# A change to a kernel

A Trainium2 kernel in raw Bass. Each change is traced through the code before it is run; then its result is given, and at the end why.

## The kernel

This version passes the check below.

~~~python
import concourse.bass as bass
from concourse import mybir
from contextlib import ExitStack
def dlrm_tower_kernel(nc, dense_ctx, ids, tables, w_top1, b_top1, w_top2, b_top2, w_top3, out):
    fp32 = mybir.dt.float32
    fp32r = mybir.dt.float32r
    i32 = mybir.dt.int32
    ALU = mybir.AluOpType
    ACT = mybir.ActivationFunctionType
    P = 128
    BATCH, NF = ids.shape
    D = tables[0].shape[1]
    NCTX = dense_ctx.shape[1]
    K1, H1 = w_top1.shape
    H2 = w_top2.shape[1]
    TILES = BATCH // P
    NPAIR = NF * (NF - 1) // 2
    NCOL = NPAIR + NCTX + 1
    assert D == P and K1 == NF * D + NCOL - 1 and H1 == 512 and BATCH % P == 0
    GF = 4
    GROUPS = [list(range(f, min(f + GF, NF))) for f in range(0, NF, GF)]
    NG = len(GROUPS)
    COL_CHUNKS = [(c, min(P, NCOL - c)) for c in range(0, NCOL, P)]
    NCC = len(COL_CHUNKS)
    FULL = NCOL // P
    REST = NCOL - FULL * P
    K2 = H1 // P
    PER = H1 // H2
    STAGES = 6
    Q = 32
    NJ = P // Q
    GE = NF + 1
    XW = 2 * GE
    QB = 2
    UNITS = Q // QB
    BANKS = 3
    ctx = ExitStack()
    with ctx:
        def sb(name, shape, dt=fp32):
            return ctx.enter_context(nc.sbuf_tensor(name, shape, dt))
        def ps(name, shape):
            return ctx.enter_context(nc.psum_tensor(name, shape, fp32))
        def sem(name):
            return ctx.enter_context(nc.semaphore(name))
        w_hi = sb("w_hi", [P, NF, H1], fp32r)
        w_lo = sb("w_lo", [P, NF, H1], fp32r)
        w_cols = sb("w_cols", [P, NCC, H1])
        w_2 = sb("w_2", [P, K2, H2])
        emb_x = sb("emb_x", [P, 2, P, Q], fp32r)
        emb = sb("emb", [P, NF * D])
        g_buf = sb("g_buf", [P, 2 * Q * XW])
        gram = sb("gram", [P, NF, NF])
        cols = sb("cols", [P, NCOL])
        ctx_rows = sb("ctx_rows", [P, TILES, NCTX])
        cols_t = sb("cols_t", [P, NCC * P])
        h1 = sb("h1", [P, H1])
        h1_t = sb("h1_t", [P, H1])
        h2 = sb("h2", [P, H2])
        b2_rows = sb("b2_rows", [P, H2])
        w3_rows = sb("w3_rows", [P, H2])
        ident = sb("ident", [P, P])
        idx = sb("idx", [P, TILES, NF], i32)
        y = sb("y", [P, TILES])
        g_raw = g_buf[:, 0:Q * XW].rearrange("p (q n) -> p q n", n=XW)
        g_turned = g_buf[:, Q * XW:2 * Q * XW].rearrange("p (n f) -> p n f", f=Q)
        stage = g_buf[:, 0:STAGES * H1].rearrange("p (s n) -> p s n", s=STAGES)
        ps_t = ps("ps_t", [P, 2, GF * P])
        ps_acc = ps("ps_acc", [P, 2, H1])
        ps_gram = ps("ps_gram", [P, BANKS, 512])
        ps_late = ps("ps_late", [P, 512])
        s_ids = sem("s_ids")
        s_ctx = sem("s_ctx")
        s_const = sem("s_const")
        s_w_raw = [sem(f"s_w_raw{s}") for s in range(STAGES)]
        s_w_late = sem("s_w_late")
        s_gather = [sem(f"s_gather{g}") for g in range(NG)]
        s_zero = sem("s_zero")
        s_ident = sem("s_ident")
        s_pads = sem("s_pads")
        s_ones = sem("s_ones")
        s_w_hi = sem("s_w_hi")
        s_w_lo = sem("s_w_lo")
        s_pe_t = sem("s_pe_t")
        s_emb_hi = sem("s_emb_hi")
        s_emb_lo = sem("s_emb_lo")
        s_emb_mm = sem("s_emb_mm")
        s_gram = sem("s_gram")
        s_act_raw = sem("s_act_raw")
        s_dve_raw = sem("s_dve_raw")
        s_turned = sem("s_turned")
        s_sum = sem("s_sum")
        s_cols = sem("s_cols")
        s_cols_t = sem("s_cols_t")
        s_cols_out = sem("s_cols_out")
        s_acc = sem("s_acc")
        s_h1 = sem("s_h1")
        s_h1_t = sem("s_h1_t")
        s_h1_out = sem("s_h1_out")
        s_l2 = sem("s_l2")
        s_h2 = sem("s_h2")
        s_y = sem("s_y")
        s_stored = sem("s_stored")
        def emb_part(part, f):
            return emb_x[:, part, :, f]
        def group_part(part, g):
            return emb_x[:, part, :, GROUPS[g][0]:GROUPS[g][-1] + 1]
        def turned_bank(n, g):
            return ps_t[:, n % 2, 0:GF * P].rearrange("p (b f) -> p b f", f=GF)[:, :, 0:len(GROUPS[g])]
        def gram_weights(q):
            return emb_x[:, 0, NJ * q:NJ * (q + 1), :].rearrange("p j f -> p (j f)")
        def gram_stream(q):
            return emb_x[:, :, NJ * q:NJ * (q + 1), 0:GE].rearrange("p x j f -> p j x f")
        def raw_blocks(t, j, k):
            rows = slice(j * Q, (j + 1) * Q)
            bank = (UNITS * t + k) % BANKS
            source = ps_gram[rows, bank, 0:QB * NJ * XW].rearrange("p (q n) -> p q n", q=QB)
            return g_raw[rows, k * QB:(k + 1) * QB, :], source[:, :, j * XW:(j + 1) * XW]
        block = ctx.enter_context(nc.Block())
        @block.sync
        def _(sp):
            def load_weights(c):
                s = c % STAGES
                if c >= STAGES:
                    sp.wait_ge(s_w_lo, c - STAGES + 1)
                sp.dma_start(stage[:, s, :], w_top1[c * P:(c + 1) * P, :]).then_inc(s_w_raw[s], 16)
            sp.dma_start(idx[:, :, :].rearrange("p t f -> p (t f)"),
                         ids.rearrange("(p t) f -> p (t f)", t=TILES)).then_inc(s_ids, 16)
            for c in range(NF):
                load_weights(c)
            sp.dma_start(w_cols[:, 0:FULL, :], w_top1[NF * D:(NF + FULL) * D, :].rearrange(
                "(c p) n -> p c n", p=P)).then_inc(s_w_late, 16)
            sp.dma_start(w_cols[0:REST - 1, FULL, :], w_top1[(NF + FULL) * D:K1, :]
                         ).then_inc(s_w_late, 16)
            sp.dma_start(w_cols[REST - 1:REST, FULL, :], b_top1.rearrange("(o n) -> o n", o=1)
                         ).then_inc(s_w_late, 16)
            sp.dma_start(w_2[:, :, :], w_top2.rearrange("(k p) n -> p k n", p=P)
                         ).then_inc(s_w_late, 16)
            rows = dense_ctx.rearrange("(q j t) c -> j q (t c)", j=NJ, t=TILES)
            for j in range(NJ):
                sp.dma_start(ctx_rows[j * Q:(j + 1) * Q, :, :].rearrange("p t c -> p (t c)"),
                             rows[j, :, :]).then_inc(s_ctx, 16)
            sp.wait_ge(s_y, TILES)
            sp.dma_start(out.rearrange("(p t) o -> p (t o)", t=TILES),
                         y[:, :]).then_inc(s_stored, 16)
            sp.wait_ge(s_stored, 16)
        @block.gpsimd
        def _(pool):
            pool.memset(ident[:, :], 0.0).then_inc(s_zero, 1)
            pool.wait_ge(s_zero, 1)
            pool.affine_select(out=ident[:, :], in_=ident[:, :], compare_op=ALU.not_equal, fill=1.0,
                               base=0, pattern=[[-1, P]], channel_multiplier=1).then_inc(s_ident, 1)
            pool.wait_ge(s_ids, 16)
            for t in range(TILES):
                for g in range(NG):
                    if t > 0:
                        pool.wait_ge(s_pe_t, NG * (t - 1) + g + 1)
                    for f in GROUPS[g]:
                        pool.indirect_dma_start(
                            out=emb[:, f * D:(f + 1) * D], out_offset=None, in_=tables[f],
                            in_offset=bass.IndirectOffsetOnAxis(ap=idx[:, t, f:f + 1], axis=0)
                        ).then_inc(s_gather[g], 16)
        @block.tensor
        def _(pe):
            def turn_group(t, g):
                n = NG * t + g
                pe.wait_ge(s_gather[g], (t + 1) * 16 * len(GROUPS[g]))
                if n >= 2:
                    pe.wait_ge(s_emb_lo, n - 1)
                for i, f in enumerate(GROUPS[g]):
                    last = pe.transpose(turned_bank(n, g)[:, :, i], emb[:, f * D:(f + 1) * D],
                                        ident[:, :])
                last.then_inc(s_pe_t, 1)
            def multiply(t, f):
                g = f // GF
                if f == 0 and t >= 2:
                    pe.wait_ge(s_h1, t - 1)
                if f == GROUPS[g][0]:
                    pe.wait_ge(s_emb_lo, NG * t + g + 1)
                    if t == 0:
                        pe.wait_ge(s_w_lo, GROUPS[g][-1] + 1)
                acc = ps_acc[:, t % 2, :]
                pe.matmul(acc, emb_part(0, f), w_hi[:, f, :], start=(f == 0), stop=False)
                pe.matmul(acc, emb_part(0, f), w_lo[:, f, :], start=False, stop=False)
                last = pe.matmul(acc, emb_part(1, f), w_hi[:, f, :], start=False, stop=False)
                if f == GROUPS[g][-1]:
                    last.then_inc(s_emb_mm, 1)
            def multiply_group(t, g):
                for f in GROUPS[g]:
                    multiply(t, f)
            def gram_unit(t, k):
                if k == 0:
                    pe.wait_ge(s_emb_lo, NG * t + NG)
                    if t == 0:
                        pe.wait_ge(s_pads, 1)
                n = UNITS * t + k
                if n >= BANKS:
                    m = n - BANKS
                    if m % 2 == 0:
                        pe.wait_ge(s_act_raw, m // 2 + 1)
                    else:
                        pe.wait_ge(s_dve_raw, m // 2 + 1)
                for i in range(QB):
                    q = k * QB + i
                    last = pe.matmul(
                        ps_gram[:, n % BANKS, i * NJ * XW:(i + 1) * NJ * XW],
                        gram_weights(q), gram_stream(q), start=True, stop=True)
                last.then_inc(s_gram, 1)
            def turn_columns(t):
                pe.wait_ge(s_cols, t + 1)
                if t > 0:
                    pe.wait_ge(s_h2, t)
                if t == 0:
                    pe.wait_ge(s_ones, 1)
                for n, (c, k) in enumerate(COL_CHUNKS):
                    turned = ps_late[0:k, n * P:(n + 1) * P].rearrange("p (q j) -> p j q", j=NJ)
                    last = pe.transpose(turned, cols[:, c:c + k], ident[:, :])
                last.then_inc(s_cols_t, 1)
            def multiply_columns(t):
                pe.wait_ge(s_cols_out, t + 1)
                if t == 0:
                    pe.wait_ge(s_w_late, 64)
                for n, (c, k) in enumerate(COL_CHUNKS):
                    last = pe.matmul(ps_acc[:, t % 2, :], cols_t[0:k, n * P:(n + 1) * P],
                                     w_cols[0:k, n, :], start=False, stop=(n == NCC - 1))
                last.then_inc(s_acc, 1)
            def turn_h1(t):
                pe.wait_ge(s_h1, t + 1)
                for k in range(K2):
                    last = pe.transpose(ps_late[:, k * P:(k + 1) * P], h1[:, k * P:(k + 1) * P],
                                        ident[:, :])
                last.then_inc(s_h1_t, 1)
            def layer_2(t):
                pe.wait_ge(s_h1_out, t + 1)
                for k in range(K2):
                    last = pe.matmul(ps_late[:, 0:H2], h1_t[:, k * P:(k + 1) * P], w_2[:, k, :],
                                     start=(k == 0), stop=(k == K2 - 1))
                last.then_inc(s_l2, 1)
            BEFORE_UNIT = [2, 1, 1, 0, 1, 1, 0, 1, 1, 0, 1, 1, 0, 1, 0, 0]
            assert len(BEFORE_UNIT) == UNITS and sum(BEFORE_UNIT) == NF - 4 * GF
            pe.wait_ge(s_ident, 1)
            turn_group(0, 0)
            turn_group(0, 1)
            for t in range(TILES):
                multiply_group(t, 0)
                turn_group(t, 2)
                multiply_group(t, 1)
                turn_group(t, 3)
                multiply_group(t, 2)
                if t > 0:
                    turn_columns(t - 1)
                turn_group(t, 4)
                if t > 0:
                    multiply_columns(t - 1)
                multiply_group(t, 3)
                turn_group(t, 5)
                if t > 0:
                    turn_h1(t - 1)
                turn_group(t, 6)
                f = 4 * GF
                for k in range(UNITS):
                    for _ in range(BEFORE_UNIT[k]):
                        multiply(t, f)
                        f += 1
                    gram_unit(t, k)
                    if t + 1 < TILES and k in (8, 12):
                        turn_group(t + 1, (k - 8) // 4)
                if t > 0:
                    layer_2(t - 1)
            t = TILES - 1
            turn_columns(t)
            multiply_columns(t)
            turn_h1(t)
            layer_2(t)
        @block.scalar
        def _(act):
            def split_weights(c):
                act.wait_ge(s_w_raw[c % STAGES], 16 * (c // STAGES + 1))
                act.activation(w_hi[:, c, :], stage[:, c % STAGES, :],
                               ACT.Copy).then_inc(s_w_hi, 1)
            def split_group(t, g):
                n = NG * t + g
                act.wait_ge(s_pe_t, n + 1)
                if t > 0:
                    act.wait_ge(s_emb_mm, n - NG + 1)
                    act.wait_ge(s_gram, UNITS * t)
                act.activation(group_part(0, g), turned_bank(n, g),
                               ACT.Copy).then_inc(s_emb_hi, 1)
            def take_columns(t):
                act.wait_ge(s_cols_t, t + 1)
                if t > 0:
                    act.wait_ge(s_acc, t)
                act.activation(cols_t[:, 0:FULL * P], ps_late[:, 0:FULL * P], ACT.Copy)
                act.activation(cols_t[0:REST, FULL * P:NCC * P], ps_late[0:REST, FULL * P:NCC * P],
                               ACT.Copy).then_inc(s_cols_out, 1)
            def relu_h1(t):
                act.wait_ge(s_acc, t + 1)
                if t > 0:
                    act.wait_ge(s_h1_t, t)
                act.activation(h1[:, :], ps_acc[:, t % 2, :], ACT.Relu).then_inc(s_h1, 1)
            def take_h1(t):
                act.wait_ge(s_h1_t, t + 1)
                if t > 0:
                    act.wait_ge(s_l2, t)
                act.activation(h1_t[:, :], ps_late[:, :], ACT.Copy).then_inc(s_h1_out, 1)
            def take_blocks(t, k):
                act.wait_ge(s_gram, UNITS * t + k + 1)
                if k == 0:
                    if t == 0:
                        act.wait_ge(s_w_lo, NF)
                    else:
                        act.wait_ge(s_turned, t)
                for j in range(NJ):
                    target, source = raw_blocks(t, j, k)
                    last = act.activation(target, source, ACT.Copy)
                last.then_inc(s_act_raw, 1)
            act.dma_start(b2_rows[:, :], b_top2.partition_broadcast(P)).then_inc(s_const, 16)
            act.dma_start(w3_rows[:, :],
                          w_top3.rearrange("k o -> (k o)").partition_broadcast(P)
                          ).then_inc(s_const, 16)
            for t in range(TILES):
                for g in range(NG):
                    if t == 0:
                        for c in GROUPS[g]:
                            split_weights(c)
                    split_group(t, g)
                    if t > 0 and g == 3:
                        take_columns(t - 1)
                    if t > 0 and g == 4:
                        relu_h1(t - 1)
                    if t > 0 and g == 5:
                        take_h1(t - 1)
                for k in range(0, UNITS, 2):
                    take_blocks(t, k)
            take_columns(TILES - 1)
            relu_h1(TILES - 1)
            take_h1(TILES - 1)
        @block.vector
        def _(dve):
            def split_weights(c):
                dve.wait_ge(s_w_hi, c + 1)
                dve.tensor_tensor(w_lo[:, c, :], stage[:, c % STAGES, :],
                                  w_hi[:, c, :].bitcast(fp32),
                                  ALU.subtract).then_inc(s_w_lo, 1)
            def split_group(t, g):
                n = NG * t + g
                dve.wait_ge(s_emb_hi, n + 1)
                dve.tensor_tensor(group_part(1, g), turned_bank(n, g),
                                  group_part(0, g).bitcast(fp32),
                                  ALU.subtract).then_inc(s_emb_lo, 1)
            def take_blocks(t, k):
                dve.wait_ge(s_gram, UNITS * t + k + 1)
                if t == 0 and k == 1:
                    dve.wait_ge(s_w_lo, NF)
                for j in range(NJ):
                    target, source = raw_blocks(t, j, k)
                    last = dve.tensor_copy(target, source)
                last.then_inc(s_dve_raw, 1)
            def turn_blocks(t):
                dve.wait_ge(s_act_raw, UNITS // 2 * (t + 1))
                dve.wait_ge(s_dve_raw, UNITS // 2 * (t + 1))
                dve.transpose(g_turned.rearrange("p n f -> p (n f)"),
                              g_raw.rearrange("p q n -> p n q")).then_inc(s_turned, 1)
            def add_parts(t):
                dve.wait_ge(s_turned, t + 1)
                dve.tensor_tensor(gram[:, :, :], g_turned[:, 0:NF, 0:NF],
                                  g_turned[:, GE:GE + NF, 0:NF], ALU.add).then_inc(s_sum, 1)
            def pack_pairs(t, f_from, f_to):
                if f_from == 0:
                    dve.wait_ge(s_sum, t + 1)
                    if t == 0:
                        dve.wait_ge(s_ctx, 16 * NJ)
                    else:
                        dve.wait_ge(s_cols_t, t)
                    dve.tensor_copy(cols[:, NPAIR:NPAIR + NCTX], ctx_rows[:, t, :])
                for f in range(f_from, f_to):
                    c = f * (NF - 1) - f * (f - 1) // 2
                    last = dve.tensor_tensor(cols[:, c:c + NF - 1 - f], gram[:, f + 1:NF, f],
                                             g_turned[:, GE + f, f + 1:NF], ALU.add)
                if f_to == NF - 1:
                    last.then_inc(s_cols, 1)
            def layer_3(t):
                if t == 0:
                    dve.wait_ge(s_const, 32)
                dve.wait_ge(s_l2, t + 1)
                dve.tensor_tensor(h2[:, :], ps_late[:, 0:H2], b2_rows[:, :],
                                  ALU.add).then_inc(s_h2, 1)
                dve.wait_ge(s_h2, t + 1)
                dve.scalar_tensor_tensor(out=h2[:, :], in0=h2[:, :], scalar=0.0,
                                         in1=w3_rows[:, :], op0=ALU.max, op1=ALU.mult,
                                         accum_out=y[:, t:t + 1]).then_inc(s_y, 1)
            dve.memset(emb_x[:, :, :, NF:Q].bitcast(fp32), 0.0).then_inc(s_pads, 1)
            dve.memset(cols[:, NCOL - 1:NCOL], 1.0).then_inc(s_ones, 1)
            for t in range(TILES):
                for g in range(NG):
                    if t == 0:
                        for c in GROUPS[g]:
                            split_weights(c)
                    split_group(t, g)
                    if t > 0:
                        if g == 0:
                            turn_blocks(t - 1)
                        if g == 1:
                            add_parts(t - 1)
                            pack_pairs(t - 1, 0, 10)
                        if g == 2:
                            pack_pairs(t - 1, 10, NF - 1)
                            if t > 1:
                                layer_3(t - 2)
                for k in range(1, UNITS, 2):
                    take_blocks(t, k)
            t = TILES - 1
            turn_blocks(t)
            add_parts(t)
            layer_3(t - 1)
            pack_pairs(t, 0, NF - 1)
            layer_3(t)
N_TABLES = 27
_INS = (["dense_ctx", "ids"] + [f"tbl_{i}" for i in range(N_TABLES)]
        + ["W_top1", "b_top1", "W_top2", "b_top2", "W_top3"])
def kernel(**inputs):
    import numpy as np
    import concourse.bacc as bacc
    from concourse.bass_utils import run_bass_kernel_spmd
    nc = bacc.Bacc("TRN2", target_bir_lowering=False, num_devices=1)
    arrays, aps = {}, {}
    for name in _INS:
        a = np.ascontiguousarray(inputs[name])
        arrays[f"in_{name}"] = a
        aps[name] = nc.dram_tensor(f"in_{name}", a.shape, mybir.dt.from_np(a.dtype),
                                   kind="ExternalInput").ap()
    batch = inputs["ids"].shape[0]
    out = nc.dram_tensor("out", (batch, 1), mybir.dt.float32, kind="ExternalOutput").ap()
    dlrm_tower_kernel(nc, aps["dense_ctx"], aps["ids"], [aps[f"tbl_{i}"] for i in range(N_TABLES)],
                      aps["W_top1"], aps["b_top1"], aps["W_top2"], aps["b_top2"], aps["W_top3"], out)
    r = run_bass_kernel_spmd(nc, [arrays], core_ids=[0])
    return r.results[0]["out"]
~~~

## The check

Each version is built for the chip and then run in the instruction-level simulator with its race detector on. The run must end, and the outputs must be finite and agree with the reference within bounds. A version can fail by a data race, a semaphore race, a deadlock, NaN or inf, wrong values, a read of memory that it has not written, or a refusal by the build. The simulator fills memory that was never written with NaN and refuses most reads of bytes that still belong to an earlier tile.

## Change 1, to the kernel above

~~~diff
--- before.py
+++ after.py
@@ -24,6 +24,8 @@
     NCC = len(COL_CHUNKS)
     FULL = NCOL // P
     REST = NCOL - FULL * P
+    CHUNK_ENDS = [max(f for f in range(NF) if f * (NF - 1) - f * (f - 1) // 2 < (n + 1) * P)
+                  for n in range(FULL)]
     K2 = H1 // P
     PER = H1 // H2
     STAGES = 6
@@ -205,23 +207,39 @@
                         ps_gram[:, n % BANKS, i * NJ * XW:(i + 1) * NJ * XW],
                         gram_weights(q), gram_stream(q), start=True, stop=True)
                 last.then_inc(s_gram, 1)
+            def turn_chunk(n):
+                c, k = COL_CHUNKS[n]
+                turned = ps_late[0:k, n * P:(n + 1) * P].rearrange("p (q j) -> p j q", j=NJ)
+                return pe.transpose(turned, cols[:, c:c + k], ident[:, :])
+            def multiply_chunk(t, n):
+                k = COL_CHUNKS[n][1]
+                return pe.matmul(ps_acc[:, t % 2, :], cols_t[0:k, n * P:(n + 1) * P],
+                                 w_cols[0:k, n, :], start=False, stop=(n == NCC - 1))
             def turn_columns(t):
                 pe.wait_ge(s_cols, t + 1)
                 if t > 0:
                     pe.wait_ge(s_h2, t)
                 if t == 0:
                     pe.wait_ge(s_ones, 1)
-                for n, (c, k) in enumerate(COL_CHUNKS):
-                    turned = ps_late[0:k, n * P:(n + 1) * P].rearrange("p (q j) -> p j q", j=NJ)
-                    last = pe.transpose(turned, cols[:, c:c + k], ident[:, :])
+                for n in range(NCC):
+                    last = turn_chunk(n)
                 last.then_inc(s_cols_t, 1)
+            def turn_last_columns(t):
+                pe.wait_ge(s_h2, t)
+                for n in range(NCC):
+                    pe.wait_ge(s_cols, t + 1 + n)
+                    turn_chunk(n).then_inc(s_cols_t, 1)
             def multiply_columns(t):
                 pe.wait_ge(s_cols_out, t + 1)
                 if t == 0:
                     pe.wait_ge(s_w_late, 64)
-                for n, (c, k) in enumerate(COL_CHUNKS):
-                    last = pe.matmul(ps_acc[:, t % 2, :], cols_t[0:k, n * P:(n + 1) * P],
-                                     w_cols[0:k, n, :], start=False, stop=(n == NCC - 1))
+                for n in range(NCC):
+                    last = multiply_chunk(t, n)
+                last.then_inc(s_acc, 1)
+            def multiply_last_columns(t):
+                for n in range(NCC):
+                    pe.wait_ge(s_cols_out, t + 1 + n)
+                    last = multiply_chunk(t, n)
                 last.then_inc(s_acc, 1)
             def turn_h1(t):
                 pe.wait_ge(s_h1, t + 1)
@@ -240,7 +258,7 @@
             pe.wait_ge(s_ident, 1)
             turn_group(0, 0)
             turn_group(0, 1)
-            for t in range(TILES):
+            for t in range(TILES - 1):
                 multiply_group(t, 0)
                 turn_group(t, 2)
                 multiply_group(t, 1)
@@ -262,13 +280,33 @@
                         multiply(t, f)
                         f += 1
                     gram_unit(t, k)
-                    if t + 1 < TILES and k in (8, 12):
+                    if k in (8, 12):
                         turn_group(t + 1, (k - 8) // 4)
                 if t > 0:
                     layer_2(t - 1)
             t = TILES - 1
-            turn_columns(t)
-            multiply_columns(t)
+            todo = list(range(NF))
+            def multiply_next(count):
+                for _ in range(count):
+                    multiply(t, todo.pop(0))
+            for g, count in ((2, 4), (3, 2), (4, 2), (5, 1), (6, 1)):
+                turn_group(t, g)
+                multiply_next(count)
+            for k in range(UNITS):
+                if k == 2:
+                    turn_columns(t - 1)
+                if k == 6:
+                    multiply_columns(t - 1)
+                if k == 10:
+                    turn_h1(t - 1)
+                if k == 14:
+                    layer_2(t - 1)
+                if k in (3, 5, 8, 9, 12, 13):
+                    multiply_next(1)
+                gram_unit(t, k)
+            multiply_next(len(todo))
+            turn_last_columns(t)
+            multiply_last_columns(t)
             turn_h1(t)
             layer_2(t)
         @block.scalar
@@ -292,6 +330,12 @@
                 act.activation(cols_t[:, 0:FULL * P], ps_late[:, 0:FULL * P], ACT.Copy)
                 act.activation(cols_t[0:REST, FULL * P:NCC * P], ps_late[0:REST, FULL * P:NCC * P],
                                ACT.Copy).then_inc(s_cols_out, 1)
+            def take_last_columns(t):
+                act.wait_ge(s_acc, t)
+                for n, (c, k) in enumerate(COL_CHUNKS):
+                    act.wait_ge(s_cols_t, t + 1 + n)
+                    act.activation(cols_t[0:k, n * P:(n + 1) * P], ps_late[0:k, n * P:(n + 1) * P],
+                                   ACT.Copy).then_inc(s_cols_out, 1)
             def relu_h1(t):
                 act.wait_ge(s_acc, t + 1)
                 if t > 0:
@@ -317,7 +361,7 @@
             act.dma_start(w3_rows[:, :],
                           w_top3.rearrange("k o -> (k o)").partition_broadcast(P)
                           ).then_inc(s_const, 16)
-            for t in range(TILES):
+            for t in range(TILES - 1):
                 for g in range(NG):
                     if t == 0:
                         for c in GROUPS[g]:
@@ -331,9 +375,20 @@
                         take_h1(t - 1)
                 for k in range(0, UNITS, 2):
                     take_blocks(t, k)
-            take_columns(TILES - 1)
-            relu_h1(TILES - 1)
-            take_h1(TILES - 1)
+            t = TILES - 1
+            for g in range(NG):
+                split_group(t, g)
+            for k in range(0, UNITS, 2):
+                take_blocks(t, k)
+                if k == 4:
+                    take_columns(t - 1)
+                if k == 8:
+                    relu_h1(t - 1)
+                if k == 12:
+                    take_h1(t - 1)
+            take_last_columns(t)
+            relu_h1(t)
+            take_h1(t)
         @block.vector
         def _(dve):
             def split_weights(c):
@@ -376,8 +431,8 @@
                     c = f * (NF - 1) - f * (f - 1) // 2
                     last = dve.tensor_tensor(cols[:, c:c + NF - 1 - f], gram[:, f + 1:NF, f],
                                              g_turned[:, GE + f, f + 1:NF], ALU.add)
-                if f_to == NF - 1:
-                    last.then_inc(s_cols, 1)
+                    if f == NF - 2 or t == TILES - 1 and f in CHUNK_ENDS:
+                        last.then_inc(s_cols, 1)
             def layer_3(t):
                 if t == 0:
                     dve.wait_ge(s_const, 32)
@@ -390,7 +445,7 @@
                                          accum_out=y[:, t:t + 1]).then_inc(s_y, 1)
             dve.memset(emb_x[:, :, :, NF:Q].bitcast(fp32), 0.0).then_inc(s_pads, 1)
             dve.memset(cols[:, NCOL - 1:NCOL], 1.0).then_inc(s_ones, 1)
-            for t in range(TILES):
+            for t in range(TILES - 1):
                 for g in range(NG):
                     if t == 0:
                         for c in GROUPS[g]:
@@ -409,9 +464,23 @@
                 for k in range(1, UNITS, 2):
                     take_blocks(t, k)
             t = TILES - 1
+            split_group(t, 0)
+            split_group(t, 1)
+            turn_blocks(t - 1)
+            split_group(t, 2)
+            layer_3(t - 2)
+            split_group(t, 3)
+            add_parts(t - 1)
+            split_group(t, 4)
+            pack_pairs(t - 1, 0, 10)
+            split_group(t, 5)
+            pack_pairs(t - 1, 10, NF - 1)
+            split_group(t, 6)
+            for k in range(1, UNITS, 2):
+                take_blocks(t, k)
+            layer_3(t - 1)
             turn_blocks(t)
             add_parts(t)
-            layer_3(t - 1)
             pack_pairs(t, 0, NF - 1)
             layer_3(t)
 N_TABLES = 27
~~~

### Trace

1. Hunks in order.
- `CHUNK_ENDS`: per full column chunk, the last feature whose pair columns start inside it.
- PE helpers `turn_chunk`, `multiply_chunk`; new `turn_last_columns`, `multiply_last_columns` wait and increment per chunk: `ps_late`, `cols`, `cols_t`, `ps_acc`, `s_cols`, `s_cols_t`, `s_cols_out`, `s_h2`, `s_acc`.
- PE loop stops at `TILES - 1`; the `t + 1 < TILES` guard goes.
- PE last tile rescheduled: multiplies from `todo`, tile t-1's late stages at k = 2, 6, 10, 14.
- ACT `take_last_columns`: per chunk copy `ps_late` to `cols_t`.
- ACT last tile: tile t-1's late stages after `take_blocks` k = 4, 8, 12.
- DVE `pack_pairs`: extra `s_cols` increments on the last tile.
- DVE last tile reordered; `layer_3(t - 1)` moves before `turn_blocks(t)`.

2. Numbers. NF = 27, NG = 7 (last group f 24..26), NPAIR = 351, UNITS = 16. NCTX and BATCH are not printed. NCOL = 352 + NCTX, so FULL ≥ 2 and NCC ≥ 3; four DMAs into `s_w_late` and a 512-column `ps_late` bound NCC ≤ 4. For small NCTX, FULL = 2 and NCC = 3. Below, T = TILES-1.

3. `CHUNK_ENDS`. Start c(f) = 26f − f(f−1)/2: c(5) = 120, c(6) = 141, c(12) = 246, c(13) = 260. So `CHUNK_ENDS` = [5, 12]. Feature 5 writes 120..140 and covers column 127; feature 12 writes 246..259 and covers 255. Increments on the last tile come at f = 5, 12, 25, three for three chunks: `s_cols` = T+1, T+2, T+3, matching `pe.wait_ge(s_cols, t + 1 + n)`. For other tiles `f == NF - 2` gives one increment, as before. With FULL = 3 the third end would be f = 26, outside `range(0, 26)`, and a fourth wait would starve; that case needs NCTX ≥ 32, which is not printed.

4. PE multiplies on the last tile: 4+2+2+1+1 = 10, six more in the unit loop, 11 at the end: 27. `multiply(T, 0)` carries `start=True` into `ps_acc[:, T%2]` after `s_h1 >= T-1`, and tile T-1 sits in the other bank. Group starts: f=0 needs `s_emb_lo >= 7T+1`, f=4 after `turn_group(T,3)` needs 7T+2, f=8 after `turn_group(T,5)` needs 7T+3; `turn_group(T,g)` needs 7T+g−1. All come from DVE `split_group` calls issued in g order. `s_emb_mm` still rises once per group.

5. Is there a wait cycle in the split phase? ACT `split_group(T,g)` needs `s_pe_t`, `s_emb_mm >= 7(T-1)+g+1` and `s_gram >= 16T`, all from tile T-1's PE work. DVE between splits: `turn_blocks(T-1)` needs ACT and DVE raw counts 8T, issued earlier; `layer_3(T-2)` needs `s_l2 >= T-1`, issued at the end of PE trip T-1; `pack_pairs(T-1,0,10)` needs `s_cols_t >= T-1`, done in trip T-1. None waits on later PE work.

6. Is there a cycle in the unit phase?
- k=2: `turn_columns(T-1)` needs `s_cols >= T` and `s_h2 >= T-1`, both issued by DVE before `split_group(t, 6)`, which unit 0 already awaited.
- k=6: `multiply_columns(T-1)` needs `s_cols_out >= T`; ACT issues it after `take_blocks(T,4)`, which needs unit 4, already issued.
- k=10: `turn_h1` needs `relu_h1(T-1)`, after `take_blocks(T,8)`, unit 8 issued.
- k=14: `layer_2` needs `take_h1(T-1)`, after `take_blocks(T,12)`, unit 12 issued.
- `gram_unit` n waits for block n−3, which needs only units up to n−3 and late stages already issued. ACT `take_blocks(T,0)` needs `s_turned >= T`, early on DVE.
Each wait is reachable, so no deadlock arises here.

7. Reuse of `ps_late` for tile T-1. `turn_columns(T-1)` follows `layer_3(T-2)` through `s_h2 >= T-1`. `turn_h1(T-1)` waits `s_h1 >= T`, behind `s_acc >= T`, behind `s_cols_out >= T`: the ACT copies have finished. `layer_2` waits `s_h1_out`. `turn_last_columns` opens with `pe.wait_ge(s_h2, t)`, closing against DVE's read in `layer_3(T-1)`, which now comes before `turn_blocks(T)` and waits for `layer_2(T-1)` at k=14.

8. `cols` and `g_buf`. `pack_pairs(T,0,26)` waits `s_cols_t >= T`, the end of `turn_columns(T-1)`, so its writes follow PE's reads. Within the last tile PE reads columns 0..127 while DVE writes 141 onward: disjoint SBUF bytes. DVE `take_blocks(T,1)` waits for unit 1, behind unit 0's `s_emb_lo >= 7T+7`, raised by `split_group(T,6)`, issued after `turn_blocks(T-1)` on DVE's FIFO queue; ACT's writes to `g_raw` wait `s_turned`.

9. `cols_t`. `take_last_columns` waits `s_acc >= T` before overwriting; `multiply_last_columns` waits `s_cols_out >= T+1+n` per chunk. Counts: `s_cols_t` and `s_cols_out` stand at T before, and reach T+3. The later `relu_h1(T)` waits `s_acc >= T+1`; `take_h1(T)` uses unchanged counters.

10. The per-chunk pipeline in `ps_late`. Its shape is `[P, 512]` fp32, 2048 bytes a partition: one bank. Chunk n occupies columns 128n..128n+127 of it, partitions 0..k−1, so every chunk touches quadrant 0 and chunks 0 and 1 all four. Does anything keep ACT's read of chunk 0 apart from PE's write of chunk 1?
- PE n=0: waits `s_cols >= T+1`, transposes into columns 0..127, `s_cols_t` = T+1.
- ACT n=0: `act.wait_ge(s_cols_t, t + 1 + n)` passes, reads `ps_late[0:128, 0:128]`.
- PE n=1: the only wait is `pe.wait_ge(s_cols, t + 1 + n)` with T+2, raised by DVE at f = 12; it writes `ps_late[0:128, 128:256]`.
DVE's f = 6..12 carry no wait on ACT, and in this phase PE waits on `s_cols_out` only in `multiply_last_columns`, after all three transposes. The ACT read and PE write are unordered in one bank and the same quadrants. The same holds for ACT n=1 against PE n=2. In the old `take_columns` one wait covered all transposes. The Trainium skill, page "PSUM — Partial Sum Buffer", states that two engines on one bank and quadrant collide even at disjoint columns, and that guarding goes by bank and quadrant, not by address.

11. Operands. The new transposes and matmuls keep their shapes; ACT reads PSUM and writes SBUF from partition 0; rows beyond k of the last `cols_t` chunk are never read. No allocation grows.

12. Weighing. The waits of the rescheduled tile close (steps 4 to 9), with NCC = 3 assumed. The fault is the missing ordering of step 10: ACT's chunk copy against PE's next transpose in the single `ps_late` bank, present in the code on every schedule and met in the last tile's column phase. The starved wait of step 3 depends on an unprinted NCTX and would come after it. The forecast is a PSUM bank conflict reported as a data race.

Verdict before the run: it fails with a data race (chance of passing: 17 in 100).

### Result

The version failed with a data race.

~~~text
PsumBankConflict: PSUM bank conflict (core 0): Activation READ(ps_late) and the earlier PE WRITE(ps_late) both use PSUM bank 7, partitions 0-31, and nothing orders them: the earlier instruction is PE instruction #2453 and engine Activation is only synchronized with PE instructions through #2451.
Prior Instruction I-4681 :  PE Matmult wait:S[s_cols]>=18 out=[dt.float32@ps_late_set+256:[[512, 112], [1, 4], [4, 32]]] in=[dt.float32@ident_set:[[128, 128], [1, 128]], dt.float32@cols_set+256:[[368, 128], [1, 112]]] start_tensor_calc=True stop_tensor_calc=True is_transpose=True tile_size=(128, 128) tile_position=(0, 0)  update:S[s_cols_t]++1
Current Instruction I-5995 : ACT Activation wait:S[s_cols_t]>=16 out=[dt.float32@cols_t_set:[[384, 128], [1, 128]]] in=[dt.float32@ps_late_set:[[512, 128], [1, 128]], 0, 1, 0] func=ActivationFunctionType.Copy  update:S[s_cols_out]++1
~~~

## Trying a fix

Step 10 found it. The message's Activation with `s_cols_t` >= 16 is ACT's chunk 0 copy; the Matmult with `s_cols` >= 18, PE #2453, is the transpose of chunk 2, 112 columns wide, in bank 7. Each later transpose needs the previous copy's `s_cols_out`.

~~~diff
--- before.py
+++ after.py
@@ -229,4 +229,5 @@
                 for n in range(NCC):
                     pe.wait_ge(s_cols, t + 1 + n)
+                    pe.wait_ge(s_cols_out, t + n)
                     turn_chunk(n).then_inc(s_cols_t, 1)
             def multiply_columns(t):
~~~

Before transpose n, `s_cols_out` must reach T+n, so ACT's copy of chunk n-1 has ended before PE writes `ps_late` again; both gaps close. At n = 0 the count T comes from `take_columns(T-1)`. Copy n-1 needs only transpose n-1, already issued, so no cycle forms. ACT alone raises the counter, in order. The message's 112 columns confirm three chunks. A hidden fault in the rescheduled tail remains the main risk. Chance of passing: 92 in 100.

The patched version passed the check.

The run confirms that `s_cols_out` orders both gaps; it does not prove each rescheduled hunk alone, and no chip ran it. The patch cures the fault and gives up the overlap of a chunk's transpose with the previous copy. At n = 0 the wait adds nothing: `multiply_columns(T-1)` already made it. "needs only transpose n-1" is false: copies also follow `act.wait_ge(s_acc, t)`, raised by earlier PE work.

## Why change 1 failed

The rule comes from the Trainium skill, page "PSUM — Partial Sum Buffer": two engines on one bank and quadrant collide even at disjoint columns. The original `take_columns` was safe because `s_cols_t` rose once per tile, after the last transpose, and the next PE write to `ps_late` followed the copies through `s_cols_out`, `s_acc` and `s_h1`. On a chip (not run), an overlap would raise a collision error and could return wrong data, by the same page.

The trace in hindsight. Step 10 decided it, with the right cause and rule. It named ACT chunk 0 against PE chunk 1, and ACT chunk 1 against PE chunk 2; the message reports ACT chunk 0 against PE chunk 2, unordered for the same reason.

Step 5 is false in one part: `s_pe_t` for groups 2 to 6 of tile T comes from `turn_group(T, g)` in the last tile's own PE work, not tile T-1's. On PE those calls follow waits on gathers, on the splits of earlier groups and on `s_h1 >= T-1`, which ACT raises in trip T-1, so no cycle arises.

Step 1 is false in one part: `multiply_last_columns` waits per chunk but raises `s_acc` only once, after its last matmul. In step 2 the four DMAs into `s_w_late` do not bound NCC, since one of them loads all FULL chunks; the `ps_late` width does. Steps 2, 3 and 12 rested on the unprinted NCTX: the `cols` row of 368 gives NCTX = 16, FULL = 2, NCC = 3, so the starved fourth wait cannot arise. The patched version keeps the schedule of steps 4 to 9 and passed, which supports those closures in the simulator.

To carry over. When a single wait between PE writes and an ACT or DVE read of PSUM is split into per-chunk waits, compute which bank and quadrants each chunk occupies: disjoint columns of one 2 KiB bank still conflict where the accesses share a quadrant, unless a wait orders the read and the write or they are moved to different banks or quadrants.
